# A change to a kernel

A Trainium2 kernel in Tile for eight cores. Each change is traced through the code before it is run; then its result is given, and at the end why.

## The kernel

This version passes the check below. Parts that the changes do not touch are left out, as marked.

~~~python
import numpy as np
import concourse.bass as bass
import concourse.tile as tile
from contextlib import ExitStack
from concourse import mybir
_N_CORES = 8
F32 = mybir.dt.float32
BF = mybir.dt.bfloat16
I32 = mybir.dt.int32
OP = mybir.AluOpType
AF = mybir.ActivationFunctionType
AX = mybir.AxisListType
L = 4
G = 4
GI = 2
NT = 197
NS = 198
TP = 99
TK = 4
TC = 396
TW = 400
EPS = 1e-5
def input_shard_spec():
    return {"x": (("core_a", "core_b", "hbm"), None, None, None)}
C_ME, C_MO, C_VC, C_KC, C_ID, C_PAD = 0, 1, 2, 10, 74, 202
ROUNDS = 8
# ... lines 27 to 33 stand in the diff
def _constants():
    c = np.zeros((128, C_N), np.float32)
    p = np.arange(128)
    c[:, C_ME] = (p // 16) % 2 == 0
    c[:, C_MO] = (p // 16) % 2 == 1
    for h in range(8):
        c[:, C_VC + h] = ((p % 64) // 8 == h) & (p % 8 < 5)
        for m in range(5):
            c[:, C_KC + h * 8 + m] = p // 16 == h
    c[:, C_ID:C_ID + 128] = np.eye(128)
    for k in range(TK):
        c[:, C_PAD + k] = np.where((TK * p + k) % NS == NT, -3.0e38, 0.0)
        c[:, C_MIN + k] = np.where((TK * p + k) % NS == NT, 3.0e38, -3.0e38)
    for i in range(ROUNDS):
        c[:, C_TH + 7 * i:C_TH + 7 * i + 7] = np.arange(1, 8) * 0.125 ** (i + 1)
    c[:, C_ADD + 4:C_ADD + 7] = 64.0
    return c
def _constants2():
# ... lines 52 to 60 stand in the diff
class GroupPool:
    def __init__(self, c, pool, mod):
        self.c, self.pool, self.mod = c, pool, mod
    def tile(self, shape, dt, tag=None, name=None, bufs=None):
        if tag is not None:
            tag = f"{tag}_{self.c.cur % self.mod}"
        return self.pool.tile(shape, dt, tag=tag, name=name, bufs=bufs)
def normalise(c, P, h, dst, dt, tag, pool, dep):
    nc = c.nc
    o = Ctx()
    def stats():
        sm = c.small
        st = sm.tile([TP, TK, 6], F32, tag="st", name="st")
        o.mv = sm.tile([TP, TK, 2], F32, tag="mv", name="mv")
# ... lines 75 to 89 left out
    def scale(k):
        def fn(e):
            q = nc.gpsimd if e == "POOL" else nc.vector
            q.tensor_scalar(out=dst.t[:, k, :], in0=h[:, k, :], scalar1=o.mv[:, k, 0:1], scalar2=o.rstd[:, k:k + 1], op0=OP.subtract, op1=OP.mult)
        return fn
    s = P.add("DVE", 1.31, stats, [dep])
    r = P.add("POOL", 1.0, power, [s])
    return [P.add({"POOL": 0.77 if dt == BF else 0.5, "DVE": 0.27}, None, scale(k), [r]) for k in range(TK)], s
def copy_on(nc, e):
    return nc.scalar.copy if e == "ACT" else nc.vector.tensor_copy
def to_columns(c, P, y, out, deps):
    nc = c.nc
    ps = Slot()
    def pe():
        ps.t = c.mm.tile([128, TK, 100], BF, tag="mm", name="pst")
        for k in range(TK):
            nc.tensor.transpose(ps.t[:, k, 0:TP], y.t[:, k, :], c.idb[0:TP, 0:TP])
    def act(e):
        copy_on(nc, e)(out=out[:, 0:TC].rearrange("p (q k) -> p q k", k=TK), in_=ps.t[:, :, 0:TP].rearrange("p k q -> p q k"))
    a = P.add("PE", 0.6, pe, deps, acq=ps)
    return P.add({"ACT": 0.38, "DVE": 0.48}, None, act, [a], rel=ps)
def rows_matmul(c, P, h, cols, parts, deps, row=None, key=None):
    nc = c.nc
    ps = Slot()
    def pe():
        ps.t = c.mm.tile([TP, TK, 128], F32, tag="mm", name="psr")
        if row is not None:
            nc.tensor.matmul(ps.t[:], lhsT=c.first[:, 0:TP], rhs=row.unsqueeze(1).broadcast_to([128, TK, 128]), start=True, stop=False, skip_group_check=True)
        for k in range(TK):
            for q, w in enumerate(parts):
                nc.tensor.matmul(ps.t[:, k, :], lhsT=(cols if key is None else cols[key])[q][:, k:TC:TK], rhs=w, start=(row is None and k == 0 and q == 0), stop=(q == len(parts) - 1), skip_group_check=True)
    def dve():
        nc.vector.tensor_tensor(out=h[:], in0=h[:], in1=ps.t[:], op=OP.add)
    a = P.add("PE", 0.55 * len(parts) + (0.6 if row is not None else 0.1), pe, deps, acq=ps)
    return P.add("DVE", 0.6, dve, [a], rel=ps)
def load_images(c, ins):
    nc = c.nc
    x, wp, xp = ins["x"], c.wp, c.xp
    c.cst = wp.tile([128, C_N], F32, name="cst")
    nc.scalar.dma_start(out=c.cst[:], in_=nc.inline_tensor(_constants(), name="cstab")[:])
    c.raw = []
    for t in range(G):
# ... lines 132 to 135 left out
        c.raw.append(raw)
        if t == 0:
# ... lines 138 to 141 left out
            nc.scalar.dma_start(out=c.cw[:], in_=ins["L0_tok_conv_w"].rearrange("(q p) d -> p q d", p=128))
            nc.scalar.dma_start(out=c.cb[:, 0, :], in_=ins["L0_tok_conv_b"][:].unsqueeze(0))
            nc.scalar.dma_start(out=c.cb[:, 1, :], in_=ins["L0_tok_cls_token"][0])
            pe = ins["L0_tok_pos_embed"][0]
            for i in range(GI):
                a, e = NS * i, NS * i + NT
                p0, p1 = -(-a // TK), e // TK
                if a % TK:
                    n = p0 * TK - a
                    nc.scalar.dma_start(out=pos[p0 - 1:p0, TK - n:TK, :], in_=pe[0:n, :].unsqueeze(0))
                nc.scalar.dma_start(out=pos[p0:p1, :, :], in_=pe[p0 * TK - a:p1 * TK - a, :].rearrange("(p k) d -> p k d", k=TK))
                if e % TK:
                    nc.scalar.dma_start(out=pos[p1:p1 + 1, 0:e - p1 * TK, :], in_=pe[p1 * TK - a:NT, :].unsqueeze(0))
            load_weights(c, ins)
    c.xt = [xp.tile([128, 6, TC], BF, name=f"xt{g}") for g in range(G)]
# ... lines 157 to 162 left out
    for g in range(G):
        for i in range(GI):
            nc.gpsimd.memset(c.xt[g][:, :, NS * i:NS * i + NS:NT], 0.0)
def embed(c, P, g, ready):
# ... lines 167 to 169 left out
    for half in range(2):
        o = Ctx()
        def perm(half=half, o=o):
            o.t = xp.tile([84, 14, 128], BF, tag=f"perm{half}", name="perm")
            nc.vector.tensor_copy(out=o.t[:].rearrange("p x (r q) -> p r x q", q=16), in_=c.raw[g][:, 1792 * half:1792 * half + 1792].rearrange("p (r x q) -> p r x q", r=8, q=16))
        pt = P.add("DVE", 0.55, perm, c.permuted[half], at=4.2 + 1.7 * g + 0.8 * half)
        c.permuted[half] = []
        for g0 in range(0, 14, 7):
            sl = Slot()
            def tr(o=o, sl=sl, g0=g0):
                sl.t = c.mm.tile([128, 7, 84], BF, tag="mm", name="psx")
                for gx in range(7):
                    nc.tensor.transpose(sl.t[:, gx, :], o.t[:, g0 + gx, :], c.idb[0:84, 0:84])
            def ev(e, half=half, g0=g0, sl=sl):
                for i in range(2):
                    base = NS * i + 1
                    src = sl.t[:].rearrange("p x (i c y) -> p i c y x", i=2, c=3)[:, i]
                    dst = xt[:, :, base:base + 196].rearrange("p (c f) (y x) -> p c f y x", f=2, x=14)[:, :, half, :, g0:g0 + 7]
                    copy_on(nc, e)(out=dst, in_=src)
            m = P.add("PE", 0.55, tr, [pt, c.ident], acq=sl)
            c.permuted[half].append(m)
            evs.append(P.add({"DVE": 0.75, "ACT": 0.6}, None, ev, [m], rel=sl))
    so = Slot()
    def conv():
        so.t = c.mm.tile([TP, 4, 128], F32, tag="mm", name="pse")
        for k in range(TK):
            for q in range(6):
                nc.tensor.matmul(so.t[:, k, :], lhsT=xt[:, q, k:TC:TK], rhs=c.cw[:, q, :], start=(k == 0 and q == 0), stop=(q == 5), skip_group_check=True)
    def add():
        nc.vector.tensor_tensor(out=h[:], in0=so.t[:], in1=c.posb[:], op=OP.add)
    m = P.add("PE", 3.4, conv, evs, acq=so)
    return P.add("DVE", 0.6, add, [m, ready], rel=so)
def positions(c, P):
    nc = c.nc
    so = Slot()
    c.posb = c.xp.tile([TP, TK, 128], F32, name="posb")
    def mm():
        so.t = c.mm.tile([TP, 4, 128], F32, tag="mm", name="psp")
        for k in range(TK):
            for q in range(2):
                nc.tensor.matmul(so.t[:, k, :], lhsT=c.sel[:, q, k:TC:TK], rhs=c.cb[:, q, :], start=(k == 0 and q == 0), stop=(q == 1), skip_group_check=True)
    def add():
        nc.vector.tensor_tensor(out=c.posb[:], in0=so.t[:], in1=c.pos[:], op=OP.add)
    m = P.add("PE", 0.9, mm, at=6.5, acq=so)
    return P.add("DVE", 0.6, add, [m], rel=so)
def attention(c, P, g, l, dep):
    nc = c.nc
    W = c.W
# ... lines 218 to 221 left out
    s = {n: Slot() for n in ("q", "k", "v", "b", "c", "s", "o0", "o1", "p0", "p1")}
    T = Ctx()
# ... lines 224 to 229 left out
    def ev_q(e):
        if e == "ACT":
            nc.scalar.activation(out=q[:, 0:TC], in_=s["q"].t[:, 0:TC], func=AF.Identity, bias=W.bias[:, l:l + 1])
        else:
            nc.vector.tensor_scalar(out=q[:, 0:TC], in0=s["q"].t[:, 0:TC], scalar1=W.bias[:, l:l + 1], scalar2=None, op0=OP.add)
# ... lines 235 to 237 left out
    def ev_k(x, col):
        def fn(e):
            if e == "ACT":
                nc.scalar.activation(out=x[:, 0:TC], in_=s["k"].t[:, 0:TC], func=AF.Copy, scale=c.cst[:, col:col + 1])
            else:
                nc.vector.tensor_scalar(out=x[:, 0:TC], in0=s["k"].t[:, 0:TC], scalar1=c.cst[:, col:col + 1], scalar2=None, op0=OP.mult)
        return fn
    def mk_kc(e_):
        q_ = nc.gpsimd if e_ == "POOL" else nc.vector
        T.kc = c.act.tile([128, GI, 64], BF, tag="kc", name="kc")
        for i in range(GI):
            for e, kx in enumerate((ke, ko)):
                q_.tensor_tensor(out=T.kc[:, i, :].rearrange("p (j e m) -> p e j m", e=2, m=8)[:, e],
                                        in0=kx[:, NS * i + 192:NS * i + 200].unsqueeze(1).broadcast_to([128, 4, 8]),
                                        in1=c.kcm[:].rearrange("p (j e m) -> p e j m", e=2, m=8)[:, e], op=OP.mult)
    def mk_yc(e_):
        q_ = nc.gpsimd if e_ == "POOL" else nc.vector
        T.yc = c.act.tile([128, GI, 8, 8], BF, tag="yc", name="yc")
        for i in range(GI):
            q_.tensor_copy(out=T.yc[:, i], in_=yt[:, NS * i + 192:NS * i + 200].unsqueeze(1).broadcast_to([128, 8, 8]))
    def mm_v():
        s["v"].t = c.mm.tile([128, GI, 128], F32, tag="mm", name="psv")
        for i in range(GI):
            nc.tensor.matmul(s["v"].t[:, i, :], lhsT=yt[:, NS * i:NS * i + 128], rhs=wv, start=(i == 0), stop=True, skip_group_check=True)
    def ev_v(e):
        copy_on(nc, e)(out=va[:, :, :, 0:16], in_=s["v"].t[:].rearrange("p i (h d) -> p i h d", d=16))
    def mm_b():
        s["b"].t = c.mm.tile([128, GI, 64], F32, tag="mm", name="psb")
        for i in range(GI):
            for e in range(2):
                nc.tensor.matmul(s["b"].t[64 * e:64 * e + 64, i, :], lhsT=yt[:, NS * i + 128:NS * i + 192], rhs=wvp[:, e], start=(i == 0), stop=True, skip_group_check=True)
    def ev_b(q_):
        for e in range(2):
            copy_on(nc, q_)(out=vb[64 * e:64 * e + 64, :, :, e, 0:16], in_=s["b"].t[64 * e:64 * e + 64].rearrange("p i (j d) -> p i j d", d=16))
    def mm_c():
        s["c"].t = c.mm.tile([128, 128], F32, tag="mm", name="psc")
        for i in range(GI):
            nc.tensor.matmul(s["c"].t[64 * i:64 * i + 64, :], lhsT=T.yc[:, i].rearrange("p h m -> p (h m)"), rhs=wv, start=True, stop=True, skip_group_check=True)
    def ev_c():
        nc.vector.tensor_tensor(out=vc[:, 0, :, 0:16], in0=s["c"].t[:].rearrange("p (h d) -> p h d", d=16),
                                in1=c.cst[:, C_VC:C_VC + 8].unsqueeze(2).broadcast_to([128, 8, 16]), op=OP.mult)
# ... lines 279 to 285 left out
        T.pc = c.pp.tile([128, NS], BF, tag="pc", name="pc")
        nc.scalar.activation(out=T.pc[:], in_=s["s"].t[:], func=AF.Exp, scale=0.25)
    def new_S(S):
        S.t = [c.mm.tile([128, 512], F32, tag="mm", name="S") for b in range(2)]
    def mm_pb(S, jj):
        def fn():
            new_S(S)
            if c.safe:
                bias_pb(S, jj)
            for i in range(GI):
                for e, kx in enumerate((ke, ko)):
                    for b in range(2):
                        j = 2 * jj + b
                        nc.tensor.matmul(S.t[b][64 * e:64 * e + 64, NS * i:NS * i + NS], lhsT=kx[32 * j:32 * j + 32, NS * i + 128:NS * i + 192],
                                         rhs=q[32 * j:32 * j + 32, NS * i:NS * i + NS], start=not c.safe, stop=True, skip_group_check=True)
        return fn
    def mm_pa(S, i, jj):
        def fn():
            new_S(S)
            if c.safe:
                bias_pa(S, i, jj)
            for e, kx in enumerate((ke, ko)):
                for b in range(2):
                    j = 2 * jj + b
                    nc.tensor.matmul(S.t[b][:, NS * e:NS * e + NS], lhsT=kx[32 * j:32 * j + 32, NS * i:NS * i + 128],
                                     rhs=q[32 * j:32 * j + 32, NS * i:NS * i + NS], start=not c.safe, stop=True, skip_group_check=True)
        return fn
    def ex(S, store, key, tag):
        def fn():
            store[key] = c.pp.tile([128, 2, 396], BF, tag=tag, name=tag, bufs=2 if tag == "pb" else 3)
            for b in range(2):
                nc.scalar.activation(out=store[key][:, b], in_=S.t[b][:, 0:396], func=AF.Exp, scale=0.25)
# ... lines 318 to 320 left out
        def fn():
            O = s[f"o{i}"].t = c.mm.tile([128, 2, 136], F32, tag="mm", name="O")
            r = 64 * i
            for n, n0 in enumerate((0, 70)):
                nc.tensor.matmul(O[:, n, :], lhsT=T.pc[r:r + 64, n0:n0 + 128], rhs=vc[r:r + 64, 0].rearrange("p h d -> p (h d)"), start=True, stop=False, skip_group_check=True)
                for hh in range(8):
                    j, e = hh // 2, hh % 2
                    nc.tensor.matmul(O[:, n, 17 * hh:17 * hh + 17], lhsT=pa[i, j // 2][:, j % 2, NS * e + n0:NS * e + n0 + 128], rhs=va[:, i, hh, :], start=False, stop=False, skip_group_check=True)
                for j in range(4):
                    nc.tensor.matmul(O[:, n, 34 * j:34 * j + 34], lhsT=pb[j // 2][:, j % 2, NS * i + n0:NS * i + n0 + 128], rhs=vb[:, i, j].rearrange("p e d -> p (e d)"), start=False, stop=True, skip_group_check=True)
        return fn
    on = {}
    def norm_o(i):
        def fn():
            O = s[f"o{i}"].t
            R = c.rall[:, l, GI * g + i]
            nc.vector.reciprocal(R, O[:].rearrange("p s (h d) -> p s h d", d=17)[:, :, :, 16])
            on[i] = c.act.tile([128, 2, 128], BF, tag=f"on{i}", name="on")
            nc.vector.tensor_tensor(out=on[i][:].rearrange("p s (h d) -> p (s h) d", d=16), in0=O[:].rearrange("p s (h d) -> p (s h) d", d=17)[:, :, 0:16],
                                    in1=R.rearrange("p s h -> p (s h)").unsqueeze(2).broadcast_to([128, 16, 16]), op=OP.mult)
        return fn
    def tr_o(i):
        def fn():
            t = s[f"p{i}"].t = c.mm.tile([128, NS], BF, tag="mm", name="pso")
            for n, n0 in enumerate((0, 70)):
                nc.tensor.transpose(t[:, n0:n0 + 128], on[i][:, n, :], c.idb[:])
        return fn
    def ev_o(i):
        def fn(e):
            copy_on(nc, e)(out=ot[:, NS * i:NS * i + NS], in_=s[f"p{i}"].t[:])
# ... lines 351 to 362 left out
            S.t = [c.mm.tile([128, 512], F32, tag="mm", name="smax") for n in range(2)]
# ... lines 364 to 373 left out
        def fn():
            T.mn[i] = c.act.tile([128, 2, 8], BF, tag=f"mn{i}", name="mn")
            nc.vector.tensor_scalar(out=T.mn[i][:], in0=T.mx[i][:], scalar1=-1.0, scalar2=None, op0=OP.mult)
# ... lines 377 to 379 left out
            S.t = c.mm.tile([8, NS], BF, tag="mm", name="mtr")
# ... lines 381 to 386 left out
    A = P.add
# ... lines 388 to 398 left out
    if c.safe:
        T.mx, T.mn, T.mt = {}, {}, {}
        for i in range(GI):
            prev = None
            for h2 in range(4):
                S = Slot(2)
                f1, f2 = maxima(i, h2, S)
                prev = A("DVE", 1.0, f2, [A("PE", 0.7, f1, [k1, k2, qe], acq=S), prev], rel=S)
# ... lines 407 to 411 left out
        S = Slot(2)
# ... lines 413 to 415 left out
    be = A({"DVE": 0.4, "ACT": 0.35}, None, ev_b, [bq], rel=s["b"])
# ... lines 417 to 434 left out
def mlp(c, P, gs, l, deps):
    nc = c.nc
    W = c.W
    S, hid, ms = {}, {}, []
    for g, dep in zip(gs, deps):
        P.g = g
        y = Ctx()
        S[g] = Slot(2)
# ... lines 443 to 445 left out
            S[g].t = [c.mm.tile([128, 512], F32, tag="mm", name="S") for b in range(2)]
# ... lines 447 to 449 left out
    def gelu(g):
        def fn():
            hid[g] = []
            for f in range(2):
                z = c.act.tile([128, TC], BF, tag=f"hid{f}", name=f"hid{f}")
                nc.scalar.activation(out=z[:], in_=S[g].t[f][:, 0:TC], func=AF.Gelu, bias=W.bias[:, 8 + 2 * l + f:9 + 2 * l + f])
                hid[g].append(z)
        return fn
    out, prev = [], None
    for g, m in zip(gs, ms):
        P.g = g
        prev = P.add("ACT", 0.95, gelu(g), ms if prev is None else [m, prev], rel=S[g], tab="gelu")
        out.append(rows_matmul(c, P, c.h[g], hid, [W.fc2[:, l, f, :] for f in range(2)], [prev, c.wready[l][1][2]], W.rowb[:, 4 + l, :], key=g))
    return out
def load_weights(c, ins):
    nc = c.nc
    W = c.W = Ctx()
    wp = c.wp
    T = "L0_tok_"
# ... lines 469 to 488 left out
def prepare_weights(c, P):
    nc, W, wp = c.nc, c.W, c.wp
    c.idb = wp.tile([128, 128], BF, name="idb")
# ... lines 492 to 496 left out
    c.first = wp.tile([128, 128], BF, name="first")
# ... lines 498 to 501 left out
    W.bias = wp.tile([128, 16], F32, name="wbias")
# ... lines 503 to 508 left out
        s[0].t = c.mm.tile([128, 32], BF, tag="mm", name="psw")
# ... lines 510 to 514 left out
        pb = s[1].t = c.mm.tile([128, 16], F32, tag="mm", name="pswb")
# ... lines 516 to 523 left out
        s[2].t = c.mm.tile([1, 4, 128], F32, tag="mm", name="pswr")
# ... lines 525 to 529 left out
        def fn():
            nc.vector.tensor_scalar(out=w[:, l, :], in0=w[:, l, :], scalar1=W.vec[:, col + l:col + l + 1], scalar2=None, op0=OP.mult)
        return fn
    A = P.add
# ... lines 534 to 567 left out
class Slot:
    def __init__(self, n=1):
        self.n, self.t = n, None
class Task:
    __slots__ = ("eng", "dur", "fn", "deps", "acq", "rel", "tab", "g", "prio", "users", "left", "end", "i", "start", "at", "alts")
class Plan:
    def __init__(self, c, banks):
        self.c, self.banks, self.tasks, self.g, self.ready = c, banks, [], 0, 0.0
    def add(self, eng, dur, fn, deps=(), acq=None, rel=None, tab=None, at=0.0):
        t = Task()
        t.alts = eng if isinstance(eng, dict) else {eng: dur}
        t.eng, t.dur, t.fn, t.acq, t.rel, t.tab, t.g = None, min(t.alts.values()), fn, acq, rel, tab, self.g
        t.deps = [d for d in deps if d is not None]
        t.at, t.users, t.left, t.end, t.i = at, [], len(t.deps), None, len(self.tasks)
# ... lines 582 to 585 left out
    def order(self, bias):
# ... lines 587 to 591 left out
        free = {e: 0.0 for e in ("PE", "ACT", "DVE", "POOL")}
# ... lines 593 to 598 left out
        while len(done) < len(tasks):
            best = None
            for e, cand in ready.items():
# ... lines 602 to 617 left out
                s0 = min(o[0] for o in opts)
# ... lines 619 to 631 left out
            d = t.alts[t.eng] * (PE_SPEED if t.eng == "PE" else 1.0)
# ... lines 633 to 636 left out
            if t.rel is not None:
                frees += [t.end + LAT] * t.rel.n
            for u in t.users:
                u.left -= 1
                if u.left == 0:
                    for e in u.alts:
                        ready[e].append((max([u.at] + [x.end + (LAT if x.eng != e else 0.1) for x in u.deps]), u))
            done.append(t)
        self.length = max(t.end for t in done)
        return done
    def run(self, bias):
        done = self.order(bias)
        c, last, credit = self.c, 0.0, 0.0
        with c.tc.manual_schedule():
            for t in done:
                c.cur = t.g
                if t.eng == "PE":
                    credit = min(credit + (t.start - last) * FILL, FILL_MAX)
                    while credit >= FILL_DUR:
                        c.nc.tensor.matmul(c.junk[:, 0:FILL_N], lhsT=c.idle[:, 0:128], rhs=c.idle[:, 0:FILL_N], start=True, stop=True, skip_group_check=True)
                        credit -= FILL_DUR
                    last = t.end
                t.fn(t.eng) if len(t.alts) > 1 else t.fn()
# ... lines 660 to 663 left out
WEIGHT = {"POOL": 1.0, "DVE": 2.0, "ACT": 1.5}
def check_sums(c, P):
    nc = c.nc
    S, T = Slot(), Ctx()
    r = c.rall[:].rearrange("p l i s h -> p (l i s h)")
    n = L * G * GI * 16
    T.c = c.wp.tile([128, 2], F32, name="ok")
    T.n = c.wp.tile([1, 2], F32, name="okn")
    c.unsafe = c.wp.tile([1, 1], I32, name="unsafe")
    def count(j, bound, op):
        def fn():
            junk = c.wp.tile([128, n], BF, name=f"okj{j}")
            nc.vector.tensor_scalar(out=junk[:], in0=r, scalar1=bound, scalar2=0.0, op0=op, op1=OP.add, accum_out=T.c[:, j:j + 1])
        return fn
    def total():
        S.t = c.mm.tile([1, 2], F32, tag="mm", name="okt")
# ... lines 680 to 684 left out
    a = P.add("DVE", 0.7, count(0, float(np.exp(-60.0)), OP.is_ge), c.normed)
    b = P.add("DVE", 0.7, count(1, float(np.exp(40.0)), OP.is_le), c.normed)
    t = P.add("PE", 0.3, total, [a, b], acq=S)
    P.add("DVE", 0.4, flag, [t], rel=S)
# ... lines 689 to 691 left out
        P.g = g
# ... lines 693 to 701 left out
        P.g = g
# ... lines 703 to 705 left out
BIAS = 6.0
PSB, PSM = 7, 1
def final_attention(c, P, g, dep):
    nc = c.nc
    h, xt, x2 = c.h[g], c.yt[g], c.q[g]
    y, y2, T = Ctx(), Ctx(), Ctx()
    yd, st = normalise(c, P, h, y, F32, "h", None, dep)
    def affine_w(e):
        (nc.gpsimd if e == "POOL" else nc.vector).tensor_tensor(out=h[:], in0=h[:], in1=c.nw[:, 0, :].unsqueeze(1).broadcast_to([TP, TK, 128]), op=OP.mult)
    def affine_b(e):
        (nc.gpsimd if e == "POOL" else nc.vector).tensor_tensor(out=h[:], in0=h[:], in1=c.nw[:, 1, :].unsqueeze(1).broadcast_to([TP, TK, 128]), op=OP.add)
    af = P.add({"POOL": 1.22, "DVE": 0.6}, None, affine_b, [P.add({"POOL": 1.22, "DVE": 0.6}, None, affine_w, yd)])
    yd, st = normalise(c, P, h, y2, BF, "y", c.act, af)
    ty = to_columns(c, P, y2, xt, yd)
    sx, sp = Slot(), Slot()
    def double():
        nc.vector.tensor_scalar(out=x2[:, 0:TC], in0=xt[:, 0:TC], scalar1=-2.0, scalar2=None, op0=OP.mult)
    def square():
        T.sq = c.fin.tile([128, TC], F32, tag="sq", name="sq")
        nc.scalar.activation(out=T.sq[:], in_=xt[:, 0:TC], func=AF.Square)
    KT = ((0, 128), (128, NT - 128))
    def tokens():
        sx.t = c.mm.tile([128, GI, 2, 128], BF, tag="mm", name="psx")
        for u in range(GI):
            for t, (n0, n) in enumerate(KT):
                nc.tensor.transpose(sx.t[0:n, u, t, :], xt[:, NS * u + n0:NS * u + n0 + n], c.idb[:])
    def values():
        T.xv = c.fin.tile([128, GI, 2, 129], BF, tag="xv", name="xv")
        nc.gpsimd.memset(T.xv[:, :, :, 128:129], 1.0)
    def ev_values(t):
        n = KT[t][1]
        def fn(e):
            copy_on(nc, e)(out=T.xv[0:n, :, t, 0:128], in_=sx.t[0:n, :, t, :])
        return fn
    def norms():
        sp.t = c.mm.tile([128, GI, 2], F32, tag="mm", name="pssq")
        for u in range(GI):
            for t, (n0, n) in enumerate(KT):
                nc.tensor.matmul(sp.t[0:n, u, t:t + 1], lhsT=T.sq[:, NS * u + n0:NS * u + n0 + n], rhs=c.ones32[:, 0:1], start=True, stop=True, skip_group_check=True)
    def ev_norms():
        T.sc = c.small.tile([128, GI, 2], F32, tag="sc", name="sc")
        for t, (n0, n) in enumerate(KT):
            nc.vector.tensor_copy(out=T.sc[0:n, :, t], in_=sp.t[0:n, :, t])
    A = P.add
    d2 = A("DVE", 0.3, double, [ty])
    sq = A("ACT", 0.38, square, [ty])
    vm = A("POOL", 0.1, values, [ty])
    tk = A("PE", 0.45, tokens, [ty], acq=sx)
    v0 = A({"ACT": 0.27, "DVE": 0.33}, None, ev_values(0), [tk, vm])
    v1 = A({"ACT": 0.27, "DVE": 0.33}, None, ev_values(1), [tk, vm])
    v2 = A("PE", 0.0, lambda: None, [v0, v1], rel=sx)
    nr = A("PE", 0.8, norms, [sq], acq=sp)
    en = A("DVE", 0.14, ev_norms, [nr], rel=sp)
    outs = []
    a = e = o = n = t = None
    for u in range(GI):
        S, so, st = Slot(2), Slot(), Slot()
        X = Ctx()
        def gram(u=u, S=S):
            S.t = [c.mm.tile([128, 512], F32, tag="mm", name="S") for t in range(2)]
            for t, (n0, n) in enumerate(KT):
                nc.tensor.matmul(S.t[t][0:n, 0:NS], lhsT=x2[:, NS * u + n0:NS * u + n0 + n], rhs=xt[:, NS * u:NS * u + NS], start=True, stop=False, skip_group_check=True)
                nc.tensor.matmul(S.t[t][0:n, 0:NS], lhsT=c.ones32[:, 0:n], rhs=T.sq[:, NS * u:NS * u + NS], start=False, stop=True, skip_group_check=True)
        def expo(u=u, S=S, X=X):
            X.d = c.fin.tile([128, TK, 128], F32, tag="d", name="d").rearrange("p k d -> p (k d)")[:, 0:2 * NS].rearrange("p (t n) -> p t n", t=2)
            X.e = c.fin.tile([128, 2, NS], BF, tag="e", name="e")
            for t, (n0, n) in enumerate(KT):
                nc.scalar.activation(out=X.d[0:n, t, :], in_=S.t[t][0:n, 0:NS], func=AF.Relu, bias=T.sc[0:n, u, t:t + 1])
            for t, (n0, n) in enumerate(KT):
                nc.scalar.activation(out=X.d[0:n, t, :], in_=X.d[0:n, t, :], func=AF.Exp, scale=-1.0)
            for t, (n0, n) in enumerate(KT):
                nc.scalar.activation(out=X.e[0:n, t, :], in_=X.d[0:n, t, :], func=AF.Exp, bias=c.mone[0:n, :])
        def pv(u=u, so=so, X=X):
            so.t = c.mm.tile([128, 2, 129], F32, tag="mm", name="O")
            for s in range(2):
                for t, (n0, n) in enumerate(KT):
                    nc.tensor.matmul(so.t[:, s, :], lhsT=X.e[0:n, t, 70 * s:70 * s + 128], rhs=T.xv[0:n, u, t, :], start=(t == 0), stop=(t == 1), skip_group_check=True)
        def norm_o(so=so, X=X):
            R = c.small.tile([128, 2], F32, tag="R2", name="R2")
            nc.vector.reciprocal(R[:], so.t[:, :, 128])
            X.on = c.act.tile([128, 2, 128], BF, tag="on", name="on")
            nc.vector.tensor_tensor(out=X.on[:], in0=so.t[:, :, 0:128], in1=R[:].unsqueeze(2).broadcast_to([128, 2, 128]), op=OP.mult)
        def tr(st=st, X=X):
            st.t = c.mm.tile([128, NS], BF, tag="mm", name="pso")
            for s in range(2):
                nc.tensor.transpose(st.t[:, 70 * s:70 * s + 128], X.on[:, s, :], c.idb[:])
        def ev(e, u=u, st=st):
            copy_on(nc, e)(out=c.ot[g][:, NS * u:NS * u + NS], in_=st.t[:])
        a = A("PE", 1.3, gram, [d2, sq], acq=S)
        e = A("ACT", 1.95, expo, [a, en, o], rel=S, tab="exp")
        o = A("PE", 0.7, pv, [e, v0, v1], acq=so)
        n = A("DVE", 0.45, norm_o, [o, t], rel=so)
        t = A("PE", 0.22, tr, [n], acq=st)
        outs.append(A({"ACT": 0.22, "DVE": 0.17}, None, ev, [t], rel=st))
    return rows_matmul(c, P, h, [c.ot[g]], [c.idb[:]], outs)
def logits(c, P, g, dep):
    nc = c.nc
    y, sf, sl = Ctx(), Slot(), Slot()
    T = Ctx()
# ... lines 805 to 807 left out
    def transpose():
        sf.t = c.mm.tile([128, TK, 100], F32, tag="mm", name="psf")
        for k in range(TK):
            nc.tensor.transpose(sf.t[:, k, 0:TP], y.t[:, k, :], c.id32[0:TP, 0:TP])
    def columns(e):
        T.x = c.fin.tile([128, TC], F32, tag="sq", name="x32")
        copy_on(nc, e)(out=T.x[:].rearrange("p (q k) -> p q k", k=TK), in_=sf.t[:, :, 0:TP].rearrange("p k q -> p q k"))
    def router():
        sl.t = c.mm.tile([TP, TK, 8], F32, tag="mm", name="psl")
        for k in range(TK):
            nc.tensor.matmul(sl.t[:, k, :], lhsT=T.x[:, k:TC:TK], rhs=c.wr[:], start=True, stop=True, skip_group_check=True)
    def keep():
        nc.vector.tensor_tensor(out=c.ltok[:, :, TK * g:TK * g + TK], in0=sl.t[:].rearrange("p k e -> p e k"), in1=c.padb[:].unsqueeze(1).broadcast_to([TP, 8, TK]), op=OP.add)
    A = P.add
    cp = A("POOL", 0.6, copy, yd)
    tr = A("PE", 0.8, transpose, yd, acq=sf)
    cl = A({"ACT": 0.38, "DVE": 0.48}, None, columns, [tr], rel=sf)
    ro = A("PE", 0.7, router, [cl], acq=sl)
    A("DVE", 0.12, keep, [ro], rel=sl)
def warm(c, n):
    for _ in range(n):
        c.nc.tensor.matmul(c.junk[:, 0:FILL_N], lhsT=c.idle[:, 0:128], rhs=c.idle[:, 0:FILL_N], start=True, stop=True, skip_group_check=True)
def select(c, ins):
    nc = c.nc
    v = nc.vector
    NTL = G * TK
    N = 8 * NTL
    def one(shape, name, dt=F32):
        return c.sel.tile(shape, dt, name=name)
    def exchange(out, in_, j, **kind):
        n = c.cc.remote_dma_broadcast_einops(out, in_, remote_sem=c.cc.sems[j], **kind)
        c.cc.wait_inc(c.cc.sems[j], n, acquire=[out])
    ev = c.ev
    exchange(ev[:].rearrange("p (r f) -> p r f", r=8), c.ltok[:], 0, rearrange="R P S F -> S P R F")
    half = one([128, 128], "half")
    nc.gpsimd.memset(half[:], -0.5)
# ... lines 844 to 849 stand in the diff
    low = one([TP, N], "low")
    v.tensor_tensor(out=low[:].rearrange("p (t k) -> p t k", k=TK), in0=ev[:].rearrange("p (t k) -> p t k", k=TK),
                    in1=c.cst[0:TP, C_MIN:C_MIN + TK].unsqueeze(1).broadcast_to([TP, N // TK, TK]), op=OP.max)
    v.tensor_reduce(out=ext[:, 1:2], in_=low[:], axis=AX.X, op=OP.min)
    v.tensor_scalar(out=ext[:, 1:2], in0=ext[:, 1:2], scalar1=-1.0, scalar2=None, op0=OP.mult)
    pe = c.mm.tile([2, TP], F32, tag="mm", name="pext")
    nc.tensor.transpose(pe[:], ext[:], c.id32[0:TP, 0:TP])
    er = one([2, 1], "er")
    v.tensor_reduce(out=er[:], in_=pe[:], axis=AX.X, op=OP.max)
    ed = one([2, 2], "ed")
    v.tensor_scalar(out=ed[:], in0=c.id32[0:2, 0:2], scalar1=er[:], scalar2=None, op0=OP.mult)
    pb = c.mm.tile([128, 2], F32, tag="mm", name="pextb")
    nc.tensor.matmul(pb[:], lhsT=c.ones32[0:2, :], rhs=ed[:], start=True, stop=True)
    ep = one([128, 2], "ep")
    v.tensor_copy(out=ep[:], in_=pb[:])
    rng = one([128, 1], "rng")
    v.tensor_tensor(out=rng[:], in0=ep[:, 0:1], in1=ep[:, 1:2], op=OP.add)
    lo = one([128, 1], "lo0")
    v.tensor_scalar(out=lo[:], in0=ep[:, 1:2], scalar1=-1.0, scalar2=None, op0=OP.mult)
    th = one([128, ROUNDS, 7], "th")
    v.tensor_scalar(out=th[:].rearrange("p r j -> p (r j)"), in0=th0, scalar1=rng[:], scalar2=None, op0=OP.mult)
    nmx = one([128, 1], "nmx")
    nc.gpsimd.tensor_scalar(out=nmx[:], in0=ep[:, 0:1], scalar1=-1.0, scalar2=None, op0=OP.mult)
    ex = one([TP, N], "ex", BF)
    zp = one([TP, 1], "zp")
    nc.scalar.activation(out=ex[:], in_=ev[:], func=AF.Exp, bias=nmx[0:TP, :], accum_out=zp[:])
    nc.gpsimd.tensor_copy(out=info[:, 2:3], in_=ep[:, 0:1])
    junk = one([TP, 7, N], "junk", BF)
    u = one([128, 7], "u0")
    v.tensor_scalar(out=u[:], in0=th[:, 0, :], scalar1=lo[:], scalar2=None, op0=OP.add)
    for r in range(ROUNDS):
# ... lines 881 to 885 left out
        for j in range(4, 7):
            nc.scalar.activation(out=junk[:, j, :], in_=ev[:], func=AF.Sign, scale=-1.0, bias=u[0:TP, j:j + 1], accum_out=cnt2[:, j - 4:j - 3])
        pc = c.mm.tile([128, 7], F32, tag="mm", name="pcnt")
        nc.tensor.matmul(pc[:], lhsT=c.ones32[0:TP, :], rhs=c.cst[0:TP, C_ADD:C_ADD + 7], start=True, stop=False, skip_group_check=True)
        nc.tensor.matmul(pc[:, 4:7], lhsT=half[0:TP, :], rhs=cnt2[:], start=False, stop=False, skip_group_check=True)
        nc.tensor.matmul(pc[:, 0:4], lhsT=c.ones[0:TP, :], rhs=cnt[:, 0:4], start=False, stop=True, skip_group_check=True)
        if r == 0:
            pz = c.mm.tile([128, 1], F32, tag="mm", name="pz")
# ... lines 894 to 903 left out
        if r + 1 < ROUNDS:
            u = c.small.tile([128, 7], F32, tag="un", name="un")
            v.scalar_tensor_tensor(out=u[:], in0=step.broadcast_to([128, 7]), scalar=nn[:], in1=w[:], op0=OP.mult, op1=OP.add)
# ... lines 907 to 909 left out
        v.scalar_tensor_tensor(out=lo2[:] if r + 1 < ROUNDS else lo2, in0=step, scalar=nn[:], in1=lo[:], op0=OP.mult, op1=OP.add)
# ... lines 911 to 914 left out
    exchange(every[:], info[:], 1, repeat="R p f -> S p R f")
    def bc(j):
        return every[0:TP, :, j:j + 1].broadcast_to([TP, 8, NTL])
    m = one([TP, 8, NTL], "m")
    mb = one([TP, 8, NTL], "mb", BF)
    v.tensor_tensor(out=mb[:], in0=c.ltok[:], in1=bc(0), op=OP.is_ge)
    warm(c, 14)
    ps = c.mm.tile([TP, 8, G, TK], F32, tag="mm", name="pslot")
    mbg = mb[:].rearrange("p e (g k) -> p e g k", k=TK)
    for k in range(TK):
        for j in range(k + 1):
            nc.tensor.matmul(ps[:, :, :, k], lhsT=c.ub[0:TP, 0:TP] if j == k else c.ones[0:TP, 0:TP], rhs=mbg[:, :, :, j], start=(k == 0 and j == 0), stop=(j == k), skip_group_check=True)
    w = one([TP, 8, NTL], "w")
    v.tensor_tensor(out=w[:], in0=c.ltok[:], in1=bc(2), op=OP.subtract)
    nc.scalar.activation(out=w[:], in_=w[:], func=AF.Exp)
    nc.scalar.activation(out=junk[:, 4, 0:8], in_=w[:, :, 0], func=AF.Gelu)
    pn = c.mm.tile([1, 8, G], F32, tag="mm", name="pn")
    for k in range(TK):
# ... lines 933 to 940 stand in the diff
    most = one([1, 1], "most")
    v.tensor_reduce(out=most[:], in_=pn[:], axis=AX.XY, op=OP.max)
    v.tensor_scalar(out=c.over[:], in0=most[:], scalar1=CAP + 0.5, scalar2=None, op0=OP.is_gt)
def experts(c, P, gs, rnd, sl, add):
    nc = c.nc
# ... lines 946 to 974 stand in the diff
        for k in range(TK):
            p = A("DVE", 0.36, pick(u, g, k))
            prev = A("PE", 0.35, gather(u, g, k, X), [p, prev], acq=X if k == 0 else None)
# ... lines 978 to 1048 stand in the diff
    n = c.cc.remote_dma_broadcast_einops(ob[:], c.og[g][:].rearrange("p k d -> p (k d)"), remote_sem=c.cc.sems[g], repeat="R p f -> S p R f")
    c.cc.wait_inc(c.cc.sems[g], n, acquire=[ob[:]])
    o = outs[0][:, :, :].rearrange("(r i) n d -> i r (n d)", r=8)
    o0, o1 = o[2 * g], o[2 * g + 1]
    q = nc.sync
    q.dma_start(out=o0[:, 0:196 * 128].rearrange("r (p f) -> p r f", f=512), in_=ob[0:49, :, :])
    q.dma_start(out=o1[:, 2 * 128:194 * 128].rearrange("r (p f) -> p r f", f=512), in_=ob[50:98, :, :])
    q.dma_start(out=o0[:, 196 * 128:].unsqueeze(0), in_=ob[49:50, :, 0:128])
    q.dma_start(out=o1[:, 0:256].unsqueeze(0), in_=ob[49:50, :, 256:512])
    q.dma_start(out=o1[:, 194 * 128:].unsqueeze(0), in_=ob[98:99, :, 0:384])
def load_expert_weights(c, ins):
# ... lines 1060 to 1074 stand in the diff
    g = nc.gpsimd
    c.nw = wp.tile([TP, 2, 128], F32, name="nw")
    g.tensor_copy(out=c.nw[:], in_=nwb[:])
    g.tensor_copy(out=c.wr[:], in_=wrb[:])
    c.id32 = c.cst[:, C_ID:C_ID + 128]
    c.ones32 = wp.tile([128, 128], F32, name="ones32")
    g.memset(c.ones32[:], 1.0)
    c.mone = wp.tile([128, 1], F32, name="mone")
    g.memset(c.mone[:], -1.0)
    c.padb = c.cst[0:TP, C_PAD:C_PAD + TK]
    st = c.st
    c.xb = [st.tile([TP, TK, 128], BF, name=f"xb{i}") for i in range(G)]
    c.ltok = st.tile([TP, 8, G * TK], F32, name="ltok")
    c.og = [st.tile([TP, TK, 128], BF, name=f"og{i}") for i in range(G)]
def load_expert_matrices(c, ins):
    nc = c.nc
    c.cst2 = c.sel.tile([128, D_N], BF, name="cst2")
    c.w1 = c.sel.tile([128, E, 512], BF, name="w1")
    c.w2w = c.sel.tile([128, E, 4, 128], BF, name="w2w")
    for t in (c.cst2[0:1, 0:1], c.w1[0:1, 0, 0:1], c.w2w[0:1, 0, 0, 0:1]):
# ... lines 1095 to 1102 stand in the diff
def moe(c, outs):
    nc = c.nc
    def add(g, a):
        nc.vector.tensor_tensor(out=c.og[g][:], in0=c.h[g][:], in1=a, op=OP.add)
# ... lines 1107 to 1124 stand in the diff
    c.heads8 = c.wp.tile([8, 64], BF, name="heads8")
    nc.vector.tensor_copy(out=c.heads[:], in_=c.idb[0:8, 0:8].unsqueeze(2).broadcast_to([8, 8, 128]))
    nc.vector.tensor_copy(out=c.heads8[:].rearrange("p (h m) -> p h m", m=8), in_=c.idb[0:8, 0:8].unsqueeze(2).broadcast_to([8, 8, 8]))
    P = Plan(c, 7)
    c.safe, c.positions, c.ident, c.permuted = True, None, None, [[], []]
    c.wready = [((None,) * 3, (None,) * 3)] * L
    for gs in PAIRS:
        layers(c, P, gs)
    P.run(BIAS)
def kernel(tc, ins, outs, debug=None, stage=None):
    nc = tc.nc
    c = Ctx()
    c.nc, c.tc = nc, tc
# ... lines 1138 to 1142 left out
    with tc.tile_pool(name="wp", bufs=1) as c.wp, tc.tile_pool(name="st", bufs=1) as c.st, \
            tc.tile_pool(name="small", bufs=2) as small, \
            tc.tile_pool(name="mm", bufs=PSB, space=PS) as mm, tc.tile_pool(name="junk", bufs=1, space=PS) as junk:
        c.junk = junk.tile([128, 512], F32, name="junk")
        c.idle = c.wp.tile([128, 512], BF, name="idle")
        nc.vector.memset(c.idle[:], 0.0)
        c.small = GroupPool(c, small, G)
        c.mm = GroupPool(c, mm, PSM)
        cc = ExitStack()
        groups = [list(range(8))]
        if outs[0] is not None:
            c.ev = c.wp.tile([TP, 8 * G * TK], F32, name="ev")
            c.every = c.wp.tile([128, 8, 4], F32, name="every")
            c.cc = cc.enter_context(tc.collective(replica_groups=groups, shared_outs=[c.ev[:], c.every[:]], sems=2))
        with tc.tile_pool(name="xp", bufs=1) as c.xp:
            load_images(c, ins)
            setup_state(c)
            load_expert_weights(c, ins)
            with tc.tile_pool(name="act", bufs=1) as act, tc.tile_pool(name="pp", bufs=1) as pp, \
                    tc.tile_pool(name="fin", bufs=1) as fin:
                c.act, c.pp, c.fin = (GroupPool(c, q, G) for q in (act, pp, fin))
# ... lines 1164 to 1172 left out
                P.run(BIAS)
# ... lines 1174 to 1176 left out
                for g in range(G):
                    mark(g, stage)
        if outs[0] is not None:
            with tc.tile_pool(name="sel", bufs=1, reuse_waits="tile") as c.sel, tc.tile_pool(name="moe", bufs=2, reuse_waits="tile") as c.moe:
                with tc.manual_schedule():
                    select(c, ins)
                cc.close()
                c.ob = [c.sel.tile([TP, 8, 512], BF, name=f"ob{i}") for i in range(G)]
                with tc.collective(replica_groups=groups, shared_outs=[t[:] for t in c.ob], sems=G) as c.cc:
                    moe(c, outs)
~~~

## The check

Each version is built for the chip and then run in the instruction-level simulator with its race detector on. The run must end, and the outputs must be finite and agree with the reference within bounds. A version can fail by a data race, a semaphore race, a deadlock, NaN or inf, wrong values, a read of memory that it has not written, or a refusal by the build. The simulator fills memory that was never written with NaN and refuses most reads of bytes that still belong to an earlier tile. Tile gives a tile its slot at its first write; tiles of one tag take their slots in the order in which the code first writes them, while other ready work may be reordered; a deadlock over slots is found when the kernel is built. The race detector takes semaphore waits and drains, with what follows from them, as order. Queue order serves between TensorE's matmuls and transposes, except in the row-tile case below; on another engine it does not order a compute instruction's write after an earlier compute instruction's read, whatever the distance. It also counts as data races, when nothing orders them, two engines on one PSUM bank and 32-partition quadrant, reads included; two matmuls from different row tiles of one tiling mode into one bank and quadrant; and two Pool instructions in which different Q7 cores both read or both write the same 16 partitions, the cores being counted from each operand's start partition. A wait on an engine's compute instruction covers its earlier compute instructions. Most reads of SBUF or PSUM bytes last written under another tensor's name are refused, padding included.

## Change 1, to the kernel above

~~~diff
--- before.py
+++ after.py
@@ -27,7 +27,7 @@
 C_TH = 206
 C_MIN, C_ADD = C_TH + 7 * ROUNDS, C_TH + 7 * ROUNDS + 4
 C_N = C_ADD + 8
-D_U, D_IO, D_BLK, D_N = 0, 128, 640, 1152
+D_U, D_IO, D_N = 0, 128, 192
 CAP = 64
 FAR = 512.0
 E = 8
@@ -52,9 +52,7 @@
     c = np.zeros((128, D_N), np.float32)
     p = np.arange(128)
     c[:, D_U:D_U + 128] = p[:, None] < p[None, :]
-    c[:, D_IO:D_IO + 8 * CAP] = np.repeat(np.arange(CAP), 8)
-    for f in range(4):
-        c[f, D_BLK + 128 * f:D_BLK + 128 * f + 128] = 1.0
+    c[:, D_IO:D_IO + CAP] = np.arange(CAP)
     return c.astype(mybir.dt.np(BF))
 class Ctx:
     cur = 0
@@ -844,6 +842,10 @@
     info = one([128, 4], "info")
     nc.gpsimd.memset(info[:, 3:4], 0.0)
     load_expert_matrices(c, ins)
+    pb1 = c.mm.tile([128, 32], BF, tag="mm", name="pb1")
+    nc.tensor.transpose(pb1[:], c.b1r[:], c.idb[0:32, 0:32])
+    c.b1 = one([128, 32], "b1")
+    v.tensor_copy(out=c.b1[:], in_=pb1[:])
     th0 = c.cst[:, C_TH:C_TH + 7 * ROUNDS]
     ext = one([TP, 2], "ext")
     v.tensor_reduce(out=ext[:, 0:1], in_=ev[:], axis=AX.X, op=OP.max)
@@ -933,8 +935,8 @@
         nc.tensor.matmul(pn[:], lhsT=c.ones[0:TP, 0:1], rhs=mbg[:, :, :, k], start=(k == 0), stop=(k == TK - 1))
     warm(c, 6)
     nc.gpsimd.tensor_tensor(out=m[:], in0=mb[:], in1=bc(1), op=OP.mult)
-    c.wb = one([TP, NTL, 8], "wb", BF)
-    nc.gpsimd.tensor_tensor(out=c.wb[:].rearrange("p t e -> p e t"), in0=w[:], in1=m[:], op=OP.mult)
+    c.wb = one([TP, NTL, 8, 2], "wb", BF)
+    nc.gpsimd.tensor_tensor(out=c.wb[:].rearrange("p t e two -> p e t two"), in0=w[:].unsqueeze(3).broadcast_to([TP, 8, NTL, 2]), in1=m[:].unsqueeze(3).broadcast_to([TP, 8, NTL, 2]), op=OP.mult)
     c.slot = one([TP, 8, NTL], "slot")
     v.scalar_tensor_tensor(out=c.slot[:], in0=mb[:], scalar=-FAR, in1=ps[:].rearrange("p e g k -> p e (g k)"), op0=OP.mult, op1=OP.add)
     c.over = one([1, 1], "over", I32)
@@ -946,29 +948,33 @@
     A = P.add
     Gm, Gw, T = {}, {}, Ctx()
     xe, gw = [], {}
+    def halved(t):
+        return t.rearrange("p e (s two) -> p e s two", two=2)
+    def spread(t):
+        return t.unsqueeze(2).broadcast_to([TP, 8, CAP // 2, 2])
     def pick(u, g, k):
         def fn():
             if k == 0:
-                Gm[u] = c.moe.tile([TP, TK, CAP, 8], BF, tag="G", name="G", bufs=4)
-            nc.vector.tensor_tensor(out=Gm[u][:, k], in0=c.io, in1=sl[:, TK * g + k, :].unsqueeze(1).broadcast_to([TP, CAP, 8]), op=OP.is_equal)
+                Gm[u] = c.moe.tile([TP, TK, 8, CAP], BF, tag="G", name="G", bufs=4)
+            nc.vector.tensor_tensor(out=halved(Gm[u][:, k]), in0=c.io, in1=spread(sl[:, TK * g + k]), op=OP.is_equal)
         return fn
     def weigh(u, g, k):
         def fn(e):
             if k == 0:
-                Gw[u] = c.moe.tile([TP, TK, CAP, 8], BF, tag="Gw", name="Gw", bufs=4)
-            (nc.gpsimd if e == "POOL" else nc.vector).tensor_tensor(out=Gw[u][:, k], in0=Gm[u][:, k], in1=c.wb[:, TK * g + k, :].unsqueeze(1).broadcast_to([TP, CAP, 8]), op=OP.mult)
+                Gw[u] = c.moe.tile([TP, TK, 8, CAP], BF, tag="Gw", name="Gw", bufs=4)
+            (nc.gpsimd if e == "POOL" else nc.vector).tensor_tensor(out=halved(Gw[u][:, k]), in0=halved(Gm[u][:, k]), in1=spread(c.wb[:, TK * g + k]), op=OP.mult)
         return fn
     def gather(u, g, k, X):
         def fn():
             if k == 0:
-                X.t = c.mm.tile([128, CAP, 8], F32, tag="mm", name="X")
+                X.t = c.mm.tile([128, 8, CAP], F32, tag="mm", name="X")
             nc.tensor.matmul(X.t[:], lhsT=c.xb[g][:, k, :], rhs=Gm[u][:, k], start=(k == 0), stop=(k == TK - 1))
         return fn
     def keep(u, X):
         def fn(e):
             if u == 0:
                 T.xs = c.moe.tile([128, 8, 2, CAP], BF, tag="xs", name="xs")
-            copy_on(nc, e)(out=T.xs[:, :, u, :].rearrange("p e s -> p s e"), in_=X.t[:])
+            copy_on(nc, e)(out=T.xs[:, :, u, :], in_=X.t[:])
         return fn
     for u, g in enumerate(gs):
         X, prev, pw = Slot(), None, None
@@ -978,71 +984,76 @@
             pw = A({"POOL": 1.2, "DVE": 0.36}, None, weigh(u, g, k), [p, pw])
         xe.append(A({"ACT": 0.5, "DVE": 0.6}, None, keep(u, X), [prev] + xe, rel=X))
         gw[u] = pw
+    hd, Y = {}, Slot(2)
     def hidden(e, H):
         def fn():
             H.t = c.mm.tile([128, 4, 128], F32, tag="mm", name="H")
-            nc.tensor.matmul(H.t[:].rearrange("p f s -> p (f s)"), lhsT=c.b1[:, e, :], rhs=c.blk, start=True, stop=False, skip_group_check=True)
             for f in range(4):
-                nc.tensor.matmul(H.t[:, f, :], lhsT=c.w1[:, e, 128 * f:128 * f + 128], rhs=T.xs[:, e].rearrange("p u s -> p (u s)"), start=False, stop=True, skip_group_check=True)
-        return fn
-    hd = {}
+                nc.tensor.matmul(H.t[:, f, :], lhsT=c.w1[:, e, 128 * f:128 * f + 128], rhs=T.xs[:, e].rearrange("p u s -> p (u s)"), start=(f == 0), stop=True, skip_group_check=True)
+        return fn
     def gelu(e, H):
         def fn():
             hd[e] = c.moe.tile([128, 4, 128], BF, tag="hd", name="hd", bufs=4)
-            nc.scalar.activation(out=hd[e][:], in_=H.t[:], func=AF.Gelu)
-        return fn
-    def turn(e, S):
+            for f in range(4):
+                nc.scalar.activation(out=hd[e][:, f], in_=H.t[:, f], func=AF.Gelu, bias=c.b1[:, 4 * e + f:4 * e + f + 1])
+        return fn
+    def turn(u, j, S):
         def fn():
             S.t = c.mm.tile([128, TK, 100], BF, tag="mm", name="gt")
             for k in range(TK):
+                nc.tensor.transpose(S.t[:, k, 0:TP], Gw[u][:, k, 2 * j:2 * j + 2].rearrange("p e s -> p (e s)"), c.idb[0:TP, 0:TP])
+        return fn
+    def turned(u, j, S):
+        def fn(q):
+            if u + j == 0:
+                T.gts = c.moe.tile([128, 2, 4, TK, 100], BF, tag="gts", name="gts")
+            copy_on(nc, q)(out=T.gts[:, u, j, :, 0:TP], in_=S.t[:, :, 0:TP])
+        return fn
+    def output(e):
+        def fn():
+            if e == 0:
+                Y.t = [c.mm.tile([128, 4, 128], F32, tag="mm", name="Y") for u in range(2)]
                 for u in range(2):
-                    nc.tensor.transpose(S.t[64 * u:64 * u + 64, k, 0:TP], Gw[u][:, k, :, e], c.idb[0:TP, 0:TP])
-        return fn
-    def turned(e, S):
+                    nc.tensor.matmul(Y.t[u][:], lhsT=c.halves[:], rhs=c.b2[:], start=True, stop=False, skip_group_check=True)
+            r, j = 64 * (e % 2), e // 2
+            for u in range(2):
+                for f in range(4):
+                    nc.tensor.matmul(Y.t[u][r:r + 64, j, :], lhsT=hd[e][:, f, 64 * u:64 * u + 64], rhs=c.w2w[:, e, f, :], start=False, stop=(f == 3), skip_group_check=True)
+        return fn
+    def kept(u, h):
         def fn(q):
-            if e == 0:
-                T.gts = c.moe.tile([128, 8, TK, 100], BF, tag="gts", name="gts")
-            copy_on(nc, q)(out=T.gts[:, e, :, 0:TP], in_=S.t[:, :, 0:TP])
-        return fn
-    def output(e, Y):
-        def fn():
-            if e % 4 == 0:
-                Y.t = c.mm.tile([128, 4, 128], F32, tag="mm", name="Y")
-            nc.tensor.matmul(Y.t[:, e % 4, :], lhsT=c.first[:], rhs=c.b2[:, e, :], start=(e % 4 == 0), stop=False, skip_group_check=True)
-            for f in range(4):
-                nc.tensor.matmul(Y.t[:, e % 4, :], lhsT=hd[e][:, f, :], rhs=c.w2w[:, e, f, :], start=False, stop=(f == 3), skip_group_check=True)
-        return fn
-    def kept(e, Y):
-        def fn(q):
-            if e == 3:
-                T.ys = c.moe.tile([128, 8, 128], BF, tag="ys", name="ys")
-            copy_on(nc, q)(out=T.ys[:, e - 3:e + 1, :], in_=Y.t[:])
-        return fn
-    def scatter(u, half, S):
-        def fn():
-            if half == 0:
+            if u + h == 0:
+                T.ys = c.moe.tile([128, 2, 4, 128], BF, tag="ys", name="ys")
+            copy_on(nc, q)(out=T.ys[:, u, 2 * h:2 * h + 2], in_=Y.t[u][:, 2 * h:2 * h + 2])
+        return fn
+    def scatter(u, h, S):
+        def fn():
+            if h == 0:
                 S.t = c.mm.tile([TP, TK, 128], F32, tag="mm", name="A")
-            for e in range(4 * half, 4 * half + 4):
+            for j in range(2 * h, 2 * h + 2):
                 for k in range(TK):
-                    nc.tensor.matmul(S.t[:, k, :], lhsT=T.gts[64 * u:64 * u + 64, e, k, 0:TP], rhs=T.ys[64 * u:64 * u + 64, e, :], start=(e == 0 and k == 0), stop=(e == 7), skip_group_check=True)
-        return fn
-    turns, yk, prev, pt = [], [], None, None
+                    nc.tensor.matmul(S.t[:, k, :], lhsT=T.gts[:, u, j, k, 0:TP], rhs=T.ys[:, u, j, :], start=(j == 0 and k == 0), stop=(j == 3), skip_group_check=True)
+        return fn
+    turns, yk, prev, pt = {}, {}, None, None
     for e in range(8):
-        H, S = Slot(), Slot()
-        h = A("PE", 0.65, hidden(e, H), xe, acq=H)
-        a = A("ACT", 0.5, gelu(e, H), [h], rel=H)
-        t = A("PE", 0.4, turn(e, S), [gw[0], gw[1]], acq=S)
-        pt = A({"DVE": 0.3, "ACT": 0.4}, None, turned(e, S), [t, pt], rel=S)
-        turns.append(pt)
-        if e % 4 == 0:
-            Y = Slot()
-        prev = A("PE", 0.45, output(e, Y), [a, prev], acq=Y if e % 4 == 0 else None)
+        H = Slot()
+        h = A("PE", 0.42, hidden(e, H), xe, acq=H)
+        a = A("ACT", 0.85, gelu(e, H), [h], rel=H)
+        prev = A("PE", 0.9 + (0.6 if e == 0 else 0), output(e), [a, prev], acq=Y if e == 0 else None)
         if e % 4 == 3:
-            yk.append(A({"ACT": 0.5, "DVE": 0.6}, None, kept(e, Y), [prev] + yk, rel=Y))
+            py = None
+            for u in range(2):
+                py = yk[u, e // 4] = A({"ACT": 0.3, "DVE": 0.33}, None, kept(u, e // 4), [prev, py, yk.get((1, 0))])
+    A("PE", 0.0, lambda: None, [yk[0, 1], yk[1, 1]], rel=Y)
+    for j in range(4):
+        for u in range(2):
+            S = Slot()
+            t = A("PE", 0.4, turn(u, j, S), [gw[u]], acq=S)
+            pt = turns[u, j] = A({"DVE": 0.3, "ACT": 0.4}, None, turned(u, j, S), [t, pt], rel=S)
     for u, g in enumerate(gs):
         S = Slot()
-        s0 = A("PE", 1.4, scatter(u, 0, S), turns[0:4] + yk[0:1], acq=S)
-        s1 = A("PE", 1.4, scatter(u, 1, S), turns[4:8] + yk[1:2] + [s0])
+        s0 = A("PE", 0.85, scatter(u, 0, S), [turns[u, 0], turns[u, 1], yk[u, 0]], acq=S)
+        s1 = A("PE", 0.85, scatter(u, 1, S), [turns[u, 2], turns[u, 3], yk[u, 1], s0])
         A("DVE", 0.6, (lambda g=g, S=S: add(g, S.t[:])), [s1], rel=S)
 def ship(c, g, outs):
     nc, ob = c.nc, c.ob[g]
@@ -1060,15 +1071,19 @@
     nc, wp = c.nc, c.wp
     F = "L0_ffn_"
     q = nc.sync
-    c.b1 = wp.tile([128, E, 128], BF, name="b1")
-    c.b2 = wp.tile([128, E, 128], BF, name="b2")
-    nc.gpsimd.memset(c.b1[:], 0.0)
+    c.b1r = wp.tile([32, 128], BF, name="b1r")
+    c.b2 = wp.tile([128, 4, 128], BF, name="b2")
+    c.halves = wp.tile([128, 128], BF, name="halves")
     nc.gpsimd.memset(c.b2[:], 0.0)
+    nc.gpsimd.memset(c.halves[:], 0.0)
+    nc.gpsimd.memset(c.halves[0:1, 0:64], 1.0)
+    nc.gpsimd.memset(c.halves[32:33, 64:128], 1.0)
     wrb = wp.tile([128, 8], BF, name="wrb")
     c.wr = wp.tile([128, 8], F32, name="wr")
     nwb = wp.tile([TP, 2, 128], BF, name="nwb")
-    q.dma_start(out=c.b1[0:4], in_=ins[F + "b1"].rearrange("e (f p) -> f e p", p=128))
-    q.dma_start(out=c.b2[0:1], in_=ins[F + "b2"][:, :].unsqueeze(0))
+    q.dma_start(out=c.b1r[:], in_=ins[F + "b1"].rearrange("e (f p) -> (e f) p", p=128))
+    for e in range(2):
+        q.dma_start(out=c.b2[32 * e:32 * e + 1], in_=ins[F + "b2"][e:8:2, :].unsqueeze(0))
     q.dma_start(out=wrb[:], in_=ins[F + "Wr"][:, :])
     q.dma_start(out=nwb[:, 0, :], in_=ins["L0_tok_norm_w"][:].unsqueeze(0).broadcast_to([TP, 128]))
     q.dma_start(out=nwb[:, 1, :], in_=ins["L0_tok_norm_b"][:].unsqueeze(0).broadcast_to([TP, 128]))
@@ -1095,8 +1110,7 @@
         nc.gpsimd.tensor_copy(out=t, in_=c.ev[0:1, 0:1])
     nc.sync.dma_start(out=c.cst2[:], in_=nc.inline_tensor(_constants2(), name="cstab2")[:])
     c.ub = c.cst2[:, D_U:D_U + 128]
-    c.blk = c.cst2[:, D_BLK:D_BLK + 512]
-    c.io = c.cst2[0:TP, D_IO:D_IO + 8 * CAP].rearrange("p (s e) -> p s e", e=8)
+    c.io = c.cst2[0:TP, D_IO:D_IO + CAP].rearrange("p (s two) -> p s two", two=2).unsqueeze(1).broadcast_to([TP, 8, CAP // 2, 2])
     nc.sync.dma_start(out=c.w1[:], in_=ins["L0_ffn_W1"].rearrange("e p f -> p e f"))
     for e in range(E):
         nc.sync.dma_start(out=c.w2w[:, e], in_=ins["L0_ffn_W2"][e].rearrange("(f p) d -> p f d", p=128))
@@ -1107,18 +1121,21 @@
         ship(c, g, outs)
     def more(g, a):
         nc.vector.tensor_tensor(out=c.h[g][:], in0=c.h[g][:], in1=a, op=OP.add)
-    def handle(rnd, fn):
-        sl = c.moe.tile([TP, G * TK, 8], BF, tag="sl", name="sl")
-        nc.vector.tensor_scalar(out=sl[:].rearrange("p t e -> p e t"), in0=c.slot[:], scalar1=FAR - CAP * rnd, scalar2=200.0, op0=OP.add, op1=OP.min)
+    def slots(rnd):
+        sl = c.moe.tile([TP, G * TK, 8, 2], BF, tag=f"sl{min(rnd, 1)}", name="sl")
+        nc.vector.tensor_scalar(out=sl[:].rearrange("p t e two -> p e t two"), in0=c.slot[:].unsqueeze(3).broadcast_to([TP, 8, G * TK, 2]), scalar1=FAR - CAP * rnd, scalar2=200.0, op0=OP.add, op1=OP.min)
+        return sl
+    def handle(rnd, sl, fn):
         P = Plan(c, 7)
         for i, gs in enumerate(PAIRS):
             P.g = 2 * i
             experts(c, P, gs, rnd, sl, fn)
-        P.run(BIAS)
+        P.run(20.0)
+    first = slots(0)
     with c.tc.If(nc.values_load(c.over[0:1, 0:1], min_val=0, max_val=1) > 0, preferred_fallthrough_block=False):
         for rnd in range(1, -(-TC // CAP)):
-            handle(rnd, more)
-    handle(0, add)
+            handle(rnd, slots(rnd), more)
+    handle(0, first, add)
 def recompute(c):
     nc = c.nc
     c.heads = c.wp.tile([8, 8, 128], BF, name="heads")
~~~

### Trace

1. Hunks in diff order.
- `_constants2`: `D_N` falls from 1152 to 192; `D_IO` holds 64 plain values; `blk` goes.
- `select`: adds `pb1` (PSUM, tag `mm`) and `c.b1` [128,32] F32; `c.wb` becomes [99,16,8,2].
- `experts`: G and Gw become [TP,TK,8,CAP], X becomes [128,8,CAP]. The gelu takes a bias. Y becomes two banks. gts is [128,2,4,TK,100], ys is [128,2,4,128]. Turns go by expert pair.
- `load_expert_weights`: `b1r` [32,128], `b2` [128,4,128], `halves` [128,128].
- `load_expert_matrices`: `c.io` is a broadcast view.
- `moe`: `slots` with tags `sl0` and `sl1`, the first tile made before the `If`; `P.run(20.0)`.

2. b1. `b1r` row 4e+f holds b1[e,128f:128f+128], so the transpose gives column 4e+f on 128 partitions. The gelu reads `c.b1[:, 4 * e + f:4 * e + f + 1]`: e=0,f=0 is column 0; e=3,f=2 is 14; e=7,f=3 is 31. `pb1` is BF like its input, as a transpose requires, with an even count of 32. `v.tensor_copy` makes the F32 copy. The bytes of `b1r` come from one DMA over all 32 rows, and `c.idb` already serves earlier transposes. `one` and `v` are defined above this point. Names `b1` and `b1r` lie in different pools.

3. pick. `c.io` is [99,8,32,2] with free steps 0,2,1. `spread(sl[:, idx])` takes [99,8,2] to [99,8,32,2] with steps 2,0,1. The output, `halved(Gm[u][:, k])`, has the same shape. Element (e, 2a+b) compares 2a+b with sl[e,b], and both copies b hold the slot. Is a fourth axis legal for a two-input vector op? The Trainium skill gives tensor-tensor three 3-D patterns and takes the partition from dim 0 separately, so three free dims fit. Values 0 to 63 and the clamp at 200 are exact in BF; out-of-range values never equal 0..63.

4. wb. The output view "p e t two" is [99,8,16,2]; w and m are broadcast to it. All 16 tokens by 8 experts by 2 copies are written on Pool before `weigh` reads `spread(c.wb[:, TK * g + k])`. `weigh` on Pool reads SBUF only. The layout of Gw follows G.

5. X and xs. The gather rhs is 8*64 = 512 columns, one bank. `T.xs[:, :, u, :]` is [128,8,64], as is X. `hidden` reads 128 columns, u outer. Does dropping the b1 matmul break accumulation in H? f=0 has start, which clears the bank's bits on all four quadrants; f=1..3 find clear bits on their own columns and overwrite. The matmuls are K=128, M=128, so no partition is missed.

6. Y. At e=0 the bias matmul writes 512 columns of both banks with start. `halves` row 0 is 1 in columns 0:64, row 32 in 64:128; b2 row 0 holds experts 0,2,4,6 and row 32 holds 1,3,5,7. Partition 0..63, column block j gets b2[2j], the upper half b2[2j+1]. Output e=0 goes to r=0,j=0; e=5 to r=64,j=2; e=7 to r=64,j=3: the same map. Bits are set by the bias matmul, so every start=False adds. All use 128 contraction rows, so no different row tiles meet; different column tiles may share a bank.

7. Kept against output. `kept(u,0)` reads columns of blocks 0,1 after e=3 while output(4) may write block 2 of the same bank. Nothing in the plan orders these. Does that collide? Y.t[u] is one tile, and Tile serializes two engines on one bank within a tensor in the order written; columns differ, so either order gives right values. ys is created at u+h=0: (1,0) depends on `py`, (0,1) on `yk.get((1, 0))`, so creation is first.

8. gts. Chain `pt` starts at j=0,u=0, where the tile is made. `Gw[u][:, k, 2 * j:2 * j + 2]` flattens to [99,128]; its transpose puts (e in pair, s) on 128 partitions, matching ys. An odd count of 99 zeroes the 100th half-word, which exists and is not read. Scatter contracts 128 rows for j=0..3; start only at j=0,k=0, other k overwrite cleared columns. The halves h=0 and h=1 wait for turns 0,1 and 2,3, and their yk.

9. Slots. Y takes two banks and the zero-length task returns `[t.end + LAT] * t.rel.n`, two. Two pairs can hold four of seven, plus scatters and H. Three open scatters beside four Y banks would leave none for H, and hd has four slots that the plan does not model. Hand pacing: gelu(0) ends 0.85 after its start, gelu(1) at 1.7, freeing two banks for output(0); gelu(4) starts near 3.4, later. Output(0) heads the longest chain, so it outranks later hiddens on path length. The selection lines 602 to 631 are left out, so starvation cannot be shown.

10. sl. `first` sits in tag `sl0` across the `If`; the six rounds inside use `sl1` with two buffers, so they never displace it. Its reader is `handle(0, first, add)`. Space: wp loses about 1.5 KiB, sel about 1.5 KiB, moe gains 1.5 KiB; no growth.

11. `nc.gpsimd.memset(c.halves[32:33, 64:128], 1.0)` starts at partition 32. Counted from its start, core 0 writes the block that core 2 wrote in the full memset. Overlapping bytes of one tile are a WAW dependence that Tile tracks, and the skill says a semaphore wait is what Pool-to-Pool order needs; Tile generates those. A later Pool write to other tiles touches different bytes, so the reading as a conflict needs the block rather than the bytes to be the unit. That stays a residual risk. DMAs of b2 rows 0 and 32 follow the full memset of b2 under Tile's order.

12. Weighing. Values, shapes, accumulation bits and first writes all agree. The remaining possibilities are a build deadlock over `mm` or hd slots and a Pool core conflict at partition 32; neither is certain on the printed lines. The riskiest new access is `kept` reading a Y bank while outputs still write it, closed by Y.t[u] being a single tile whose bank Tile serializes. The forecast is that it should pass.

Verdict before the run: it passes the check (chance of passing: 69 in 100).

### Result

The version passed the check.

## Why change 1 passed

A near version deadlocked:

~~~text
concourse.bass_interp.DeadlockException: Deadlock detected!
Tile sl_13067 (needed by I-13066, BassTileConditionalBlock from kernel.py::1135) is waiting for a slot of tag 'sl' (without tag= or offset=, a tile's tag is its name) of pool 'moe' (bufs=2); only 1 of that tag's slots is held (by sl_13050), but this control-flow block can't start until as many are free as its body uses.
If the tiles on a line above must be live at the same time, raise bufs= for their tag or give some of them another tag.
Core 0, ins I-16460, InstTensorTensor from kernel.py::959 deadlocked waiting for instruction I-15987, InstTensorTensor from kernel.py::959 to start in instruction I-16460
[cut]
~~~

From that version to this one:

~~~diff
--- before.py
+++ after.py
@@ -1123,5 +1123,5 @@
         nc.vector.tensor_tensor(out=c.h[g][:], in0=c.h[g][:], in1=a, op=OP.add)
     def slots(rnd):
-        sl = c.moe.tile([TP, G * TK, 8, 2], BF, tag="sl", name="sl")
+        sl = c.moe.tile([TP, G * TK, 8, 2], BF, tag=f"sl{min(rnd, 1)}", name="sl")
         nc.vector.tensor_scalar(out=sl[:].rearrange("p t e two -> p e t two"), in0=c.slot[:].unsqueeze(3).broadcast_to([TP, 8, G * TK, 2]), scalar1=FAR - CAP * rnd, scalar2=200.0, op0=OP.add, op1=OP.min)
         return sl
~~~

The place most easily broken is `first = slots(0)`, made before `tc.If` and read only after it, by `handle(0, first, add)`. The pool `moe` has `bufs=2`. The body runs `range(1, -(-TC // CAP))`, rounds 1 to 6, and each makes its own `slots(rnd)` tile.

With `tag="sl"` everywhere, `first` holds one of two slots while the body uses both. The near version's message gives the rule that decides the case: the block "can't start until as many are free as its body uses". It names tag `sl`, `bufs=2`, one slot held by `sl_13050` and the waiting `BassTileConditionalBlock`. `sl_13050` is `first`: only `slots` makes tiles of that tag, and `first = slots(0)` is its only call before the block. Its readers after the block are the picks of round 0. They write `G` tiles, and tiles of one tag are first written in code order, so they come after the block's own picks and the wait never ends.

Here `tag=f"sl{min(rnd, 1)}"` puts `first` in `sl0` and all six rounds in `sl1`, so both `sl1` slots are free when the block starts. That expression is the only difference between the two versions.

The kernel before the change also used `tag="sl"`, but `handle` made the tile itself and `handle(0, add)` came after the `If`, so none was held across it.

On a chip. No chip run of this version is shown, and a pass in the simulator leaves that open.

The trace in hindsight. The forecast was right. Step 10 comes nearest: it names the line, `sl0` and `sl1`, but justifies it only by "so they never displace it". The risk was a block that cannot start, which step 12 does not rank.

Step 10 is also false in "wp loses about 1.5 KiB". Old `b1` and `b2` took 2048 bytes each per partition; `b1r`, `b2` and `halves` take 256, 1024 and 256, so `wp` loses 2560 bytes, 2.5 KiB. Its conclusion of no growth stands.

Step 9 rested on left-out scheduling lines. The pass settles, for the build and the simulator, its doubt over `mm` and `hd` slots, and step 11's doubt over the Pool memset at partition 32.

To carry over. When a tile's creation moves from after a Tile `If` to before it, check whether the body takes slots of the same tag: a slot held across the block must leave free as many as the body uses, or the held tile needs its own tag.
